# A change to a kernel

A Trainium2 kernel in raw Bass. Each change is traced through the code before it is run; then its result is given, and at the end why.

## The inputs

From the reference program:

~~~python
kernel_name = 'mk_xattn_ffn_d2_seqx_r8_44d623'
~~~

The reference program's inputs, by name, type and shape:

~~~text
x: float32 [32, 128, 128]
ctx_1024: float32 [32, 120, 128]
L0_xattn_fm_w: float32 [8, 8]
L0_xattn_fm_b: float32 [8]
L0_xattn_fc_w: float32 [128, 256]
L0_xattn_fc_b: float32 [128]
L0_ffn_w_red: float32 [128, 16]
L0_ffn_wg: float32 [8, 16]
L0_ffn_w1: float32 [8, 128, 512]
L0_ffn_b1: float32 [8, 512]
L0_ffn_w2: float32 [8, 512, 128]
L0_ffn_b2: float32 [8, 128]
L1_xattn_ln_g: float32 [128]
L1_xattn_ln_b: float32 [128]
L1_xattn_cln_g: float32 [128]
L1_xattn_cln_b: float32 [128]
L1_xattn_Wq: float32 [128, 1024]
L1_xattn_Wkv: float32 [128, 128]
L1_xattn_Wo: float32 [1024, 128]
L1_xattn_Wff1: float32 [128, 1024]
L1_xattn_Wff2: float32 [512, 128]
L1_ffn_router_w: float32 [8, 128]
L1_ffn_w1: float32 [8, 128, 512]
L1_ffn_w2: float32 [8, 512, 128]
~~~

## The kernel

This version passes the check below. Parts that the changes do not touch are left out, as marked.

~~~python
from contextlib import ExitStack
import concourse.bass as bass
from concourse import mybir
F32 = mybir.dt.float32
BF16 = mybir.dt.bfloat16
U32 = mybir.dt.uint32
I32 = mybir.dt.int32
ALU = mybir.AluOpType
ACT = mybir.ActivationFunctionType
AX = mybir.AxisListType.X
B = 32
S = 128
D = 128
C = 120
H = 16
E = 8
F = 512
FC = F // 128
G = 4
HD0 = 8
# ... lines 21 to 28 stand in the diff
K_SIGN = K_SEL1 + (H // 2) * C
K_SCOL = K_SIGN + 512
K_IOTA8 = K_SCOL + 1
K_EOFF = K_IOTA8 + E
# ... lines 33 to 39 stand in the diff
    eng.wait_ge(sem, n)
def steps(eng, begin, first, last, end, unroll, body):
    for i in range(begin, first):
        body(i, i % unroll)
    with eng.Fori(first, last + 2 - unroll, unroll) as i:
        for u in range(unroll):
            body(i + u if u else i, (first + u) % unroll)
    for i in range(last + 1, end + 1):
        body(i, i % unroll)
def alone(eng, tick, *waits):
    if all(isinstance(n, int) for _, n in waits):
        for sem, n in waits:
            reached(eng, sem, n)
        return
    for sem, n in waits:
        reached(eng, sem, n)
    eng.sem_inc(tick[eng.engine.name], 1)
def at_step(i, n):
    return isinstance(i, int) and i == n
def inside(i, shift, n=B):
    return not isinstance(i, int) or 0 <= i + shift < n
def build(nc, A):
    ctx = ExitStack()
    with ctx:
        def sb(name, shape, dt=F32):
            return ctx.enter_context(nc.sbuf_tensor(name, shape, dt))
# ... lines 66 to 74 stand in the diff
        wz = sb("wz", [D, G, 128])
        wv0 = sb("wv0", [D, 128])
# ... lines 77 to 82 left out
        wgn = sb("wgn", [E, 16])
        wgT = sb("wgT", [16, E])
        wsq = sb("wsq", [E, 4])
        halves = sb("halves", [128, 2])
        router = [sb(f"router{n}", [D, E]) for n in range(2)]
        w1 = sb("w1", [D, E, F])
        w2 = sb("w2", [128, E, FC, D])
# ... lines 90 to 101 left out
        trib = sb("trib", [128, 128], BF16)
# ... lines 103 to 123 stand in the diff
        rst = sb("rst", [128, 2, 4])
# ... lines 125 to 129 left out
        qf = sb("qf", [128, 2, 1024])
# ... lines 131 to 142 left out
        on = sb("on", [128, 1024])
# ... lines 144 to 150 stand in the diff
        topi = sb("topi", [128, 8], U32)
# ... lines 152 to 154 left out
        junk = sb("junk", [128, 8])
# ... lines 156 to 163 stand in the diff
        hT = sb("hT", [128, 2, F])
        yo = sb("yo", [128, 4, D])
        ld_cst, ld_x0, ld_x, ld_w0, ld_moe0 = (sem(n) for n in ("ld_cst", "ld_x0", "ld_x", "ld_w0", "ld_moe0"))
        ld_w1, ld_moe1 = sem("ld_w1"), sem("ld_moe1")
        made = sem("made")
        tick = {"DVE": sem("tick_vector"), "Pool": sem("tick_gpsimd")}
        made_p = sem("made_p")
        made_t = sem("made_t")
        made_z = sem("made_z")
        with nc.Block() as block:
            @block.sync
            def _(sp):
                sp.dma_start(cst[:], A["cst"]).then_inc(ld_cst, 16)
                sp.dma_start(x[:, 0:2, :], A["x"][:, 0:2, :]).then_inc(ld_x0, 16)
                sp.dma_start(cx[:, 0:2, :], A["cx"][:, 0:2, :]).then_inc(ld_x0, 16)
                sp.dma_start(x[:, 2:B, :], A["x"][:, 2:B, :]).then_inc(ld_x, 16)
                sp.dma_start(cx[:, 2:B, :], A["cx"][:, 2:B, :]).then_inc(ld_x, 16)
                sp.dma_start(w1[:], A["w1_0"]).then_inc(ld_moe0, 16)
                sp.dma_start(w2[:], A["w2_0"]).then_inc(ld_moe0, 16)
                sp.dma_start(b2[:], A["b2"].partition_broadcast(128)).then_inc(ld_moe0, 16)
            @block.scalar
            def _(act):
                for dst, src in ((wz[:], A["wz"]), (zbias[:], A["zb"]), (vbias[:], A["vb"].partition_broadcast(128)),
                                 (fcw[:], A["fcw"]), (fcb[:], A["fcb"].partition_broadcast(128)),
                                 (wred[:], A["wred"]), (wg[:], A["wg"])):
                    act.dma_start(dst, src).then_inc(ld_w0, 16)
                for dst, src in ((wq[:], A["wq"]), (wk2[:, 0, :], A["wk"]), (wk2[:, 1, :], A["wk"]), (wv1[:], A["wv"]),
                                 (wo[:], A["wo"]), (wf1[:], A["wf1"]), (wf2[:], A["wf2"]), (lnp[:], A["lnp"]),
                                 (router[1][:], A["router"])):
# ... lines 193 to 199 stand in the diff
                v.memset(v0[:, :, :, 16:17], 1.0).then_inc(made, 1)
                v.memset(v1[:, :, HD1:HD1 + 1], 1.0).then_inc(made, 1)
                v.wait_ge(ld_cst, 16)
                v.tensor_copy(identb[:], ident).then_inc(made, 1)
                v.tensor_copy(trib[:], cst[:, K_TRI:K_TRI + 128]).then_inc(made, 1)
                v.tensor_copy(oneb[:], cst[:, K_ONE:K_ONE + 128]).then_inc(made, 1)
                for j in range(4):
                    v.tensor_scalar(sel0[:, j, :], cst[:, K_SEL0:K_SEL0 + G * C], cst[:, K_QUART + j:K_QUART + j + 1],
                                    None, ALU.mult).then_inc(made, 1)
                v.tensor_copy(sel1[:].rearrange("p a b -> p (a b)"), cst[:, K_SEL1:K_SEL1 + 8 * C]).then_inc(made, 1)
                v.tensor_copy(base[:], cst[:, K_EOFF:K_EOFF + E]).then_inc(made, 1)
                v.wait_ge(ld_w0, 112)
# ... lines 212 to 227 stand in the diff
                v.wait_ge(made_t, 2)
                v.tensor_copy(router[0][:], bank[1][:, 0:E]).then_inc(made, 1)
# ... lines 230 to 242 stand in the diff
            chain = sems["chain"]
            K = sems["K"]
# ... lines 245 to 247 left out
            if part == 0:
                v.tensor_copy(lgs[:], logits).then_inc(chain, 1)
# ... lines 250 to 268 left out
            else:
                n = 6 if layer == 0 else 8
                v.tensor_tensor(pos[:], ranks, base[:], ALU.add).then_inc(chain, 1)
                after(n + 1)
                v.tensor_tensor_reduce(junk2[:], pos[:], hot[:, 0, :], 1.0, 0.0, ALU.mult, ALU.add,
                                       slf[:, 0:1]).then_inc(chain, 1)
                if layer == 1:
                    v.tensor_tensor_reduce(junk[:], pos[:], hot[:, 1, :], 1.0, 0.0, ALU.mult, ALU.add,
                                           slf[:, 1:2]).then_inc(chain, 1)
# ... lines 278 to 284 stand in the diff
             "x_stat", "x_rstd", "x_norm", "tf_done", "tf_out", "zq_done", "zk_done", "zv_done", "q_exp",
             "k_exp", "vz_done", "v_exp", "q_cast", "xpb_done"))
        (sm_done, max_done, mt_done, mt_out, st_done, p_exp, pv_done, rec_done, on_done, ot_done, ot_out,
         fc_done, x1_done) = (sem("a_" + n) for n in (
             "sm_done", "max_done", "mt_done", "mt_out", "st_done", "p_exp", "pv_done", "rec_done", "on_done",
             "ot_done", "ot_out", "fc_done", "x1_done"))
        (xr_stat, xr_rstd, xr_norm, tr_done, tr_out, lg_done, rk_done, chain, gexp) = (sem("a_" + n) for n in (
# ... lines 292 to 299 stand in the diff
                mtp = bank[3][:, 0:64].bitcast(BF16)
                def body(i, p):
# ... lines 302 to 322 left out
                        st(1)
# ... lines 324 to 330 stand in the diff
                        for c in range(2):
                            mm = pe.transpose(bank[6][:, 128 * c:128 * c + 128], on[:, 128 * c:128 * c + 128], ident)
# ... lines 333 to 395 left out
            def _(act):
                def body(i, p):
# ... lines 398 to 449 left out
            def _(v):
                def body(i, p):
                    q = 1 - p
                    if inside(i, -1):
                        v.wait_ge(pv_done, 4 * i)
                        o = bank[7][:, 0:H * 17].rearrange("p (h e) -> p h e", e=17)
                        v.reciprocal(rec[:].rearrange("p (h e) -> p h e", e=1), o[:, :, 16:17]).then_inc(rec_done, 1)
                        v.wait_ge(rec_done, i)
                        v.tensor_tensor(on[:, 0:256].rearrange("p (h e) -> p h e", e=16), o[:, :, 0:16],
                                        rec[:].rearrange("p (h e) -> p h e", e=1).broadcast_to([128, H, 16]),
                                        ALU.mult).then_inc(on_done, 1)
                    if inside(i, -2):
# ... lines 462 to 473 stand in the diff
                        v.bn_stats(st6[:, 0, :], xi).then_inc(x_stat, 1)
                        alone(v, tick, (x_stat, 2 * (i + 3) + 1))
                        v.bn_aggr(mv[:, q, :], st6[:, 0, :]).then_inc(x_stat, 1)
                    if inside(i, -2):
                        v.wait_ge(lg_done, i - 1)
# ... lines 479 to 513 left out
            def _(pool):
                def body(i, p):
# ... lines 516 to 532 left out
                    if inside(i, 0):
                        reached(pool, x1_done, i - 1)
                        pool.tensor_tensor(xpb[:, p, :], x[:, bass.ds(i, 1), :].rearrange("p b d -> p (b d)"),
                                           fcb[:], ALU.add).then_inc(xpb_done, 1)
                    if inside(i, -1):
                        alone(pool, tick, (xr_stat, 2 * i))
                        pool.tensor_scalar(rstt[:, 1:2], mv1[:, q, 1:2], EPS, None, ALU.add).then_inc(xr_rstd, 1)
# ... lines 540 to 553 stand in the diff
                @block.vector
                def _(v):
                    count = [0]
                    def step(ins):
                        count[0] += 1
                        ins.then_inc(tab, 1)
                        v.wait_ge(tab, count[0])
# ... lines 561 to 566 stand in the diff
                    step(v.tensor_copy(tint[:], n))
                    step(v.tensor_scalar(tint[:], tint[:], 7, None, ALU.arith_shift_right))
# ... lines 569 to 573 left out
                    ex, row, s1 = (trow[:, k, 0:NT] for k in range(3))
                    step(v.memset(ex, 0.0))
                    step(v.tensor_scalar(row, t, 128.0, None, ALU.mult))
                    for e in range(E):
                        step(v.scalar_tensor_tensor(out=ex, in0=t, scalar=cum[0:1, e:e + 1], in1=ex,
                                                    op0=ALU.is_ge, op1=ALU.add))
                        step(v.tensor_scalar(s1, t, cum[0:1, e:e + 1], dd[0:1, e:e + 1], ALU.is_ge, ALU.mult))
# ... lines 581 to 601 stand in the diff
                    else:
# ... lines 603 to 606 left out
                if layer == 0:
                    @block.sync
                    def _(sp):
                        sp.dma_start(b1, A["b1"].partition_broadcast(128)).then_inc(ld_moe0, 16)
                else:
                    @block.scalar
                    def _(act):
# ... lines 614 to 624 stand in the diff
                            pool.wait_ge(scat[q], 8 * B)
                    else:
                        for q in range(2):
                            pool.wait_ge(scat2[q], 16 * B)
        table_and_pads(0, NT0, "t0_")
        def experts(layer, NT, tag):
# ... lines 631 to 636 stand in the diff
            ld = (ld_moe0, 64) if layer == 0 else (ld_moe1, 32)
            with nc.Block() as block:
# ... lines 639 to 647 stand in the diff
                            load(1, 1)
                        if inside(t, 4, NT):
                            load(t + 4, k)
                    steps(sp, -2, 5, last - 4, NT, 4, body)
# ... lines 652 to 662 stand in the diff
                @block.tensor
                def _(pe):
                    def body(t, k):
                        p = k % 2
                        if inside(t, 2, NT):
# ... lines 668 to 674 stand in the diff
                            e = pe.value_load(etab[0:1, bass.ds(t + 1, 1)], min_val=0, max_val=E - 1)
                            reached(pe, (hb_done if layer == 0 else g_done), t)
# ... lines 677 to 698 left out
                def _(act):
                    def body(t, k):
                        p = k % 2
                        if inside(t, 2, NT):
                            act.wait_ge(t_done, t + 3)
                            reached(act, h_done, t + 1)
                            act.activation(xtT[:, p, :], bank[6 + p][:, 0:128], ACT.Copy).then_inc(t_out, 1)
                        if inside(t, 1, NT):
                            reached(act, ht_done, t)
                            if layer == 0:
                                act.wait_ge(hb_done, t + 2)
                                act.activation(hg[:, 1 - p, :], hb[:, 1 - p, :], ACT.Gelu).then_inc(g_done, 1)
                            else:
                                act.wait_ge(h_done, t + 2)
                                act.activation(hg[:, 1 - p, :], bank[1 - p][:, :], ACT.Gelu).then_inc(g_done, 1)
                    steps(act, -2, 5, last, NT, 4, body)
                @block.vector
                def _(v):
                    def body(t, k):
                        p = k % 2
                        if inside(t, 1, NT) and layer == 0:
                            if at_step(t, -1):
                                v.wait_ge(ld_moe0, 64)
                            e = v.value_load(etab[0:1, bass.ds(t + 1, 1)], min_val=0, max_val=E - 1)
                            reached(v, g_done, t)
                            v.wait_ge(h_done, t + 2)
                            v.tensor_tensor(hb[:, 1 - p, :], bank[1 - p][:, :],
                                            shared[:, bass.ds(e * F, F)],
                                            ALU.add).then_inc(hb_done, 1)
                        if inside(t, -1, NT):
                            if layer == 0:
                                e = v.value_load(etab[0:1, bass.ds(t - 1, 1)], min_val=0, max_val=E - 1)
                            v.wait_ge(y_done, t)
                            k1 = (k - 1) % 4
                            if inside(t, -5, NT):
                                v.wait_ge(y_out[k1], 4 * (t - 1 - k1))
                            if layer == 0:
                                v.tensor_tensor(yo[:, k1, :], bank[5 - p][:, 0:D],
                                                b2[:].rearrange("p e d -> p (e d)")[:, bass.ds(e * D, D)],
                                                ALU.add).then_inc(y_sb, 1)
                            else:
                                v.tensor_copy(yo[:, k1, :], bank[5 - p][:, 0:D]).then_inc(y_sb, 1)
                        if inside(t, 0, NT):
                            v.wait_ge(ht_done, t + 1)
                            reached(v, y_done, t - 1)
                            v.tensor_copy(hT[:, p, :], bank[2 + p][:, :]).then_inc(ht_out, 1)
# ... lines 745 to 753 stand in the diff
             "kv_done", "kv_out", "q_cast"))
        q_out_v = sem("b_q_out_v")
        (sm_done, max_done, mt_done, mt_out, st_done, p_exp, pv_done, rec_done, on_done, ot_done, ot_out,
         ff_done, g_tanh, s_step, x3_done, acc_done) = (sem("b_" + n) for n in (
# ... lines 758 to 774 stand in the diff
                def body(i, p):
# ... lines 776 to 826 left out
                    if inside(i, -1):
# ... lines 828 to 834 stand in the diff
                        reached(pe, kv_out, 3 * (i + 2))
                        pe.transpose(bank[7][:, 0:128], xn[:, p, :], ident)
                        pe.transpose(bank[7][:, 128:128 + C], cn[:, p, :], ident[0:C, 0:C]).then_inc(tf_done, 1)
# ... lines 838 to 896 left out
            def _(act):
                def body(i, p):
# ... lines 899 to 926 left out
                    if inside(i, 2):
                        act.wait_ge(q_done, 2 * i + 5)
                        act.activation(qf[:, p, 0:512], bank[4][:, :], ACT.Copy).then_inc(q_out, 1)
                        act.wait_ge(kv_done, i + 3)
# ... lines 931 to 936 stand in the diff
            def _(v):
                def body(i, p):
# ... lines 939 to 951 left out
                    if inside(i, -2):
                        v.wait_ge(acc_done, i - 1)
                        xo = x[:, bass.ds(i - 2, 1), :].rearrange("p b d -> p (b d)")
                        v.tensor_tensor(xo, bank[6][:, 0:D], xo, ALU.add).then_inc(x3_done, 1)
                        alone(v, tick, (x3_done, i - 1))
                        v.bn_stats(st6[:, 1, :], xo).then_inc(xr_stat, 1)
                        alone(v, tick, (xr_stat, 2 * (i - 2) + 1))
                        v.bn_aggr(mv1[:, p, :], st6[:, 1, :]).then_inc(xr_stat, 1)
# ... lines 960 to 967 stand in the diff
                        v.bn_stats(st6[:, 0, :], xi).then_inc(x_stat, 1)
# ... lines 969 to 972 left out
                    if inside(i, -2):
# ... lines 974 to 981 stand in the diff
                    if inside(i, 0):
                        v.wait_ge(g_tanh, i + 1)
                        v.scalar_tensor_tensor(out=sg[:], in0=sg[:], scalar=1.0, in1=bank[4][:, :], op0=ALU.add,
                                               op1=ALU.mult).then_inc(s_step, 1)
# ... lines 986 to 1017 left out
                    if inside(i, 2):
                        v.wait_ge(q_done, 2 * i + 6)
                        v.tensor_copy(qf[:, p, 512:1024], bank[5][:, :]).then_inc(q_out_v, 1)
# ... lines 1021 to 1037 stand in the diff
                        pool.wait_ge(xr_rstd, 2 * (i - 2) + 1)
                        pool.tensor_tensor(rst[:, p, 1:2], rstt[:, 1:2], halves[:, 0:1], ALU.pow).then_inc(xr_rstd, 1)
                    if inside(i, 1):
                        reached(pool, sm_done, 4 * (i + 1))
                        alone(pool, tick, (q_out, i + 2))
                        pool.tensor_copy(qb[:, 0, 0:512], qf[:, q, 0:512]).then_inc(q_cast, 1)
                    if inside(i, 3):
                        alone(pool, tick, (x_stat, 2 * (i + 3) + 2), (c_stat, 2 * (i + 3) + 2))
                        pool.tensor_scalar(rstt[:, 0:1], mv[:, q, 1:2], 1.0 + EPS, EPS * EPS, ALU.mult,
                                           ALU.add).then_inc(x_rstd, 1)
                        pool.tensor_scalar(rstt[0:C, 2:3], mvc[0:C, q, 1:2], EPS, None, ALU.add).then_inc(x_rstd, 1)
                        pool.wait_ge(x_rstd, 4 * (i + 3) + 2)
                        pool.tensor_tensor(rst[:, q, 0:1], rstt[:, 0:1], halves[:, 0:1], ALU.pow).then_inc(x_rstd, 1)
                        pool.tensor_tensor(rst[0:C, q, 2:3], rstt[0:C, 2:3], halves[0:C, 0:1],
                                           ALU.pow).then_inc(x_rstd, 1)
# ... lines 1053 to 1107 stand in the diff
    k[:, K_ID:K_ID + 128] = np.eye(128)
    k[:, K_TRI:K_TRI + 128] = r[:, None] < r[None, :]
# ... lines 1110 to 1116 left out
    k[:, K_IOTA8:K_IOTA8 + E] = np.arange(E)
    k[:, K_EOFF:K_EOFF + E] = np.arange(E) * REGION
# ... lines 1119 to 1124 stand in the diff
           L1_xattn_cln_b, L1_xattn_Wq, L1_xattn_Wkv, L1_xattn_Wo, L1_xattn_Wff1, L1_xattn_Wff2,
           L1_ffn_router_w, L1_ffn_w1, L1_ffn_w2):
# ... lines 1127 to 1140 left out
    arrays = dict(
        cst=shape_constants(np), x=n(x).transpose(1, 0, 2), cx=n(ctx_1024).transpose(1, 0, 2), wz=wz, zb=zb,
# ... lines 1143 to 1151 left out
    A = {k[3:]: nc.dram_tensor(k, a.shape, mybir.dt.from_np(a.dtype), kind="ExternalInput").ap()
         for k, a in arrays.items()}
    A["out"] = nc.dram_tensor("out_x", (S, B, D), F32, kind="ExternalOutput").ap()
# ... lines 1155 to 1157 left out
~~~

## The check

Each version is built for the chip and then run in the instruction-level simulator with its race detector on. The run must end, and the outputs must be finite and agree with the reference within bounds. A version can fail by a data race, a semaphore race, a deadlock, NaN or inf, wrong values, a read of memory that it has not written, or a refusal by the build. The simulator fills memory that was never written with NaN and refuses most reads of bytes that still belong to an earlier tile.

## Change 1, to the kernel above

~~~diff
--- before.py
+++ after.py
@@ -21,8 +21,11 @@
 HD1 = 64
 EPS = 1e-5
 OFF = -200.0
+ROW = D + 1
+PITCH = 144
 REGION = B * S + 128
 DUMMY = E * REGION
+PADS = E + E - 1
 NT0 = B + E - 1
 NT1 = 2 * B + E - 1
 K_ID, K_TRI, K_ONE, K_SEL0, K_SEL1 = 0, 128, 256, 384, 384 + G * C
@@ -33,7 +36,9 @@
 K_PART = K_EOFF + E
 K_TILE = K_PART + 1
 K_QUART = K_TILE + NT1 + 1
-K_N = K_QUART + 4
+K_BACK = K_QUART + 4
+K_PAD = K_BACK + 2 * B
+K_N = K_PAD + 2 * PADS
 def reached(eng, sem, n):
     if isinstance(n, int) and n <= 0:
         return
@@ -66,9 +71,9 @@
         def sem(name):
             return ctx.enter_context(nc.semaphore(name))
         bank = [ctx.enter_context(nc.psum_tensor(f"bank{n}", [128, 512], F32)) for n in range(8)]
-        xs = [nc.dram_tensor(f"sorted{n}", (DUMMY + 128, D), F32, kind="Internal").ap() for n in range(2)]
-        ys = [nc.dram_tensor(f"expert_out{n}", (NT * 128, D), F32, kind="Internal").ap()
-              for n, NT in enumerate((NT0, NT1))]
+        xs = [nc.dram_tensor(f"sorted{n}", (DUMMY + (E - 1) * 128, PITCH), F32, kind="Internal").ap() for n in range(2)]
+        ys = [nc.dram_tensor(f"expert_out{n}", ((1 + n) * B * S + PADS * 128, D), F32, kind="Internal").ap()
+              for n in range(2)]
         cst = sb("cst", [128, K_N])
         x = sb("x_sb", [S, B, D])
         cx = sb("cx", [C, B, D])
@@ -103,21 +108,17 @@
         oneb = sb("oneb", [128, 128], BF16)
         sel0 = sb("sel0", [128, 4, G * C], BF16)
         sel1 = sb("sel1", [128, 8, C], BF16)
-        zero = sb("zero", [128, D])
         ident = cst[:, K_ID:K_ID + 128]
         base = sb("base", [128, E])
-        slot = sb("slot", [128, B, 2], U32)
         slotp = sb("slotp", [128, 2, 2], U32)
         gsum = sb("gsum", [128, B])
         gate = sb("gate", [128, 2, B])
         padidx = sb("padidx", [128, E], U32)
-        tcnt = sb("tcnt", [128, 6, E])
+        tcnt = sb("tcnt", [128, 4, E])
         tint = sb("tint", [128, E], I32)
         trow = sb("trow", [1, 3, NT1])
         etab = sb("etab", [1, NT1 + 8], I32)
         rtab = sb("rtab", [1, NT1 + 8], I32)
-        slotf = sb("slotf", [128, B, 2])
-        slott = sb("slott", [128, 2, B, 2])
         mv = sb("mv", [128, 2, 2])
         mvc = sb("mvc", [128, 2, 2])
         st6 = sb("st6", [128, 3, 6])
@@ -144,7 +145,7 @@
         oT = sb("oT", [128, 1024])
         sg = sb("sg", [128, F])
         sgo = sb("sgo", [128, 2, F])
-        xr = sb("xr", [128, 2, D])
+        xr = sb("xr", [128, 2, 2, ROW])
         xrT = sb("xrT", [128, 128])
         lgs = sb("lgs", [128, 8])
         top = sb("top", [128, 8])
@@ -156,8 +157,9 @@
         junk2 = sb("junk2", [128, 8])
         slf = sb("slf", [128, 2])
         negm = sb("negm", [128, 1])
-        yg = sb("yg", [128, 2, 2, D])
-        xt = sb("xt", [128, 4, D])
+        yg = sb("yg", [128, 2, D])
+        xt = sb("xt", [128, 4, ROW])
+        back = sb("back", [128, 4], U32)
         xtT = sb("xtT", [128, 2, 128])
         hb = sb("hb", [128, 2, F])
         hg = sb("hg", [128, 2, F])
@@ -193,7 +195,6 @@
                     act.dma_start(dst, src).then_inc(ld_w1, 16)
             @block.vector
             def _(v):
-                v.memset(zero[:], 0.0).then_inc(made, 1)
                 v.memset(mx[:], 0.0).then_inc(made, 1)
                 v.memset(halves[:, 0:1], -0.5).then_inc(made, 1)
                 v.memset(halves[:, 1:2], 0.5).then_inc(made, 1)
@@ -212,16 +213,16 @@
                 v.tensor_tensor(wz[:].rearrange("p g c -> p (g c)"), wz[:].rearrange("p g c -> p (g c)"),
                                 cst[:, K_SIGN:K_SIGN + 512], ALU.mult).then_inc(made, 1)
                 v.tensor_tensor(zbias[:], zbias[:], cst[:, K_SCOL:K_SCOL + 1], ALU.mult).then_inc(made, 1)
-                v.wait_ge(made, 17)
+                v.wait_ge(made, 16)
                 v.tensor_copy(wv0[:].rearrange("p (g j e) -> p g j e", g=G, j=4),
                               wz[:].rearrange("p g (j e) -> p g j e", j=4)[:, :, :, 0:HD0]).then_inc(made, 1)
                 v.tensor_tensor_reduce(wgn[:], wg[:], wg[:], 1.0, 0.0, ALU.mult, ALU.add,
                                        wsq[:, 0:1]).then_inc(made, 1)
                 v.wait_ge(made_p, 1)
                 v.tensor_scalar(wsq[:, 2:3], wsq[:, 1:2], 1e-4, None, ALU.max).then_inc(made, 1)
+                v.wait_ge(made, 19)
+                v.reciprocal(wsq[:, 3:4], wsq[:, 2:3]).then_inc(made, 1)
                 v.wait_ge(made, 20)
-                v.reciprocal(wsq[:, 3:4], wsq[:, 2:3]).then_inc(made, 1)
-                v.wait_ge(made, 21)
                 v.tensor_scalar(wgn[:], wg[:], wsq[:, 3:4], None, ALU.mult).then_inc(made, 1)
                 v.wait_ge(made_t, 1)
                 v.tensor_copy(wgT[:], bank[0][0:16, 0:E]).then_inc(made, 1)
@@ -230,13 +231,13 @@
             @block.gpsimd
             def _(pool):
                 pool.memset(kz, 0.0).then_inc(made_z, 1)
-                pool.wait_ge(made, 19)
+                pool.wait_ge(made, 18)
                 pool.tensor_tensor(wsq[:, 1:2], wsq[:, 0:1], halves[0:E, 1:2], ALU.pow).then_inc(made_p, 1)
             @block.tensor
             def _(pe):
+                pe.wait_ge(made, 21)
+                pe.transpose(bank[0][0:16, 0:E], wgn[:], ident[0:E, 0:E]).then_inc(made_t, 1)
                 pe.wait_ge(made, 22)
-                pe.transpose(bank[0][0:16, 0:E], wgn[:], ident[0:E, 0:E]).then_inc(made_t, 1)
-                pe.wait_ge(made, 23)
                 pe.matmul(bank[1][:, 0:E], wred[:], wgT[:], start=True, stop=True).then_inc(made_t, 1)
         def route(layer, v, p, b, sems, part):
             logits, ranks, totals = sems["logits"], sems["ranks"], sems["totals"]
@@ -278,7 +279,6 @@
                 v.tensor_tensor(base[:], base[:], totals, ALU.add).then_inc(chain, 1)
                 n += 3 + layer
                 after(n)
-                reached(v, sems["kept"], b - 1)
                 v.tensor_copy(slotp[:, p, 0:1 + layer], slf[:, 0:1 + layer]).then_inc(chain, 1)
         (x_stat, x_rstd, x_norm, tf_done, tf_out, zq_done, zk_done, zv_done, q_exp, k_exp, vz_done, v_exp,
          q_cast, xpb_done) = (sem("a_" + n) for n in (
@@ -292,8 +292,8 @@
             "xr_stat", "xr_rstd", "xr_norm", "tr_done", "tr_out", "lg_done", "rk_done", "chain", "gexp"))
         scat = [sem(f"a_scat{p}") for p in range(2)]
         c_copy = sem("a_c_copy")
-        kept0 = sem("a_kept")
-        ROUTE0 = dict(logits=bank[0][:, 0:E], ranks=bank[2][:, 0:E], totals=bank[2][:, 64:64 + E], chain=chain, kept=kept0, K=10)
+        back0, back1 = sem("a_back"), sem("b_back")
+        ROUTE0 = dict(logits=bank[0][:, 0:E], ranks=bank[2][:, 0:E], totals=bank[2][:, 64:64 + E], chain=chain, K=10)
         with nc.Block() as block:
             @block.tensor
             def _(pe):
@@ -324,7 +324,7 @@
                     if inside(i, -2):
                         pe.wait_ge(xr_norm, i - 1)
                         pe.wait_ge(q_exp, nxt + 1)
-                        pe.transpose(bank[6][:, 256:384], xr[:, p, :], ident).then_inc(tr_done, 1)
+                        pe.transpose(bank[6][:, 256:384], xr[:, p, 0, 0:D], ident).then_inc(tr_done, 1)
                     if inside(i, -1):
                         pe.wait_ge(q_exp, nxt + 1)
                         pe.wait_ge(on_done, i)
@@ -462,12 +462,12 @@
                         v.wait_ge(xr_rstd, 2 * (i - 1))
                         if inside(i, -4):
                             v.wait_ge(scat[p], 8 * (i - 2 - p))
-                        v.tensor_scalar(xr[:, p, :], x[:, bass.ds(i - 2, 1), :].rearrange("p b d -> p (b d)"),
+                        v.tensor_scalar(xr[:, p, 0, 0:D], x[:, bass.ds(i - 2, 1), :].rearrange("p b d -> p (b d)"),
                                         mv1[:, p, 0:1], rst[:, p, 1:2], ALU.subtract, ALU.mult).then_inc(xr_norm, 1)
                     if inside(i, 3):
                         if at_step(i, -3):
                             v.wait_ge(ld_x0, 32)
-                            v.wait_ge(made, 24)
+                            v.wait_ge(made, 23)
                         elif at_step(i, -1):
                             v.wait_ge(ld_x, 32)
                         xi = x[:, bass.ds(i + 3, 1), :].rearrange("p b d -> p (b d)")
@@ -540,14 +540,16 @@
                         pool.wait_ge(xr_rstd, 2 * i - 1)
                         pool.tensor_tensor(rst[:, q, 1:2], rstt[:, 1:2], halves[:, 0:1], ALU.pow).then_inc(xr_rstd, 1)
                     if inside(i, -2):
-                        alone(pool, tick, (chain, 10 * (i - 1)))
-                        pool.tensor_copy(slot[:, bass.ds(i - 2, 1), 0:1].rearrange("p a b -> p (a b)"),
-                                         slotp[:, p, 0:1]).then_inc(kept0, 1)
+                        alone(pool, tick, (xr_norm, i - 1))
+                        pool.tensor_copy(xr[:, p, 0, D:ROW].bitcast(U32),
+                                         cst[:, bass.ds(K_BACK + 2 * (i - 2), 1)]).then_inc(back0, 1)
+                        alone(pool, tick, (chain, 10 * (i - 1)), (back0, i - 1))
                         pool.indirect_dma_start(xs[0], bass.IndirectOffsetOnAxis(ap=slotp[:, p, 0:1], axis=0),
-                                                xr[:, p, :], None).then_inc(scat[p], 16)
+                                                xr[:, p, 0, :], None).then_inc(scat[p], 16)
                 steps(pool, -3, 5, 28, B + 1, 2, body)
         def table_and_pads(layer, NT, tag):
-            tab, pads = sem(tag + "tab"), sem(tag + "pads")
+            tab, pads, pad_zero = sem(tag + "tab"), sem(tag + "pads"), sem(tag + "pad_zero")
+            pad = qf[:].rearrange("p a b -> p (a b)")[:, 0:PADS * ROW].rearrange("p (k a) -> p k a", a=ROW)
             gt = sem(tag + "gates")
             ge = sem(tag + "gate_exp")
             with nc.Block() as block:
@@ -561,6 +563,9 @@
                     n, tl, cum, dd = (tcnt[:, k, :] for k in range(4))
                     step(v.tensor_scalar(pos[:], base[:], cst[:, K_PART:K_PART + 1], None, ALU.add))
                     step(v.tensor_copy(padidx[:], pos[:]))
+                    v.wait_ge(pad_zero, 1)
+                    step(v.tensor_copy(pad[:, :, D:ROW].bitcast(U32).rearrange("p k a -> p (k a)"),
+                                       cst[:, K_PAD + layer * PADS:K_PAD + (layer + 1) * PADS]))
                     v.memset(junk[:], 1.0).then_inc(gt, 1)
                     step(v.tensor_tensor(n, base[:], cst[:, K_EOFF:K_EOFF + E], ALU.subtract))
                     step(v.tensor_scalar(n, n, 127.0, None, ALU.add))
@@ -581,21 +586,7 @@
                         step(v.tensor_tensor(row, row, s1, ALU.add))
                     step(v.tensor_scalar(s1, ex, float(E - 1), None, ALU.min))
                     step(v.tensor_copy(etab[:, 0:NT], s1))
-                    step(v.tensor_scalar(s1, row, float(DUMMY), None, ALU.min))
-                    step(v.tensor_copy(rtab[:, 0:NT], s1))
-                    dl, diff = tcnt[:, 4, :], tcnt[:, 5, :]
-                    step(v.tensor_tensor(dl, cum, tl, ALU.subtract))
-                    step(v.scalar_tensor_tensor(out=dl, in0=dl, scalar=128.0, in1=cst[:, K_EOFF:K_EOFF + E],
-                                                op0=ALU.mult, op1=ALU.subtract))
-                    step(v.tensor_tensor(diff[:, 1:E], dl[:, 1:E], dl[:, 0:E - 1], ALU.subtract))
-                    part = slice(0, 1 + layer)
-                    step(v.tensor_copy(slotf[:, :, part], slot[:, :, part]))
-                    step(v.tensor_copy(slott[:, 1, :, part], slotf[:, :, part]))
-                    for e in range(1, E):
-                        step(v.tensor_scalar(slott[:, 0, :, part], slotf[:, :, part], float(e * REGION),
-                                             diff[:, e:e + 1], ALU.is_ge, ALU.mult))
-                        step(v.tensor_tensor(slott[:, 1, :, part], slott[:, 1, :, part], slott[:, 0, :, part], ALU.add))
-                    step(v.tensor_copy(slot[:, :, part], slott[:, 1, :, part]))
+                    step(v.tensor_copy(rtab[:, 0:NT], row))
                     step(v.tensor_copy(base[:], cst[:, K_EOFF:K_EOFF + E]))
                     if layer == 0:
                         step(v.reciprocal(gate[:, 0, :], gsum[:]))
@@ -614,11 +605,13 @@
                         act.activation(gate[:, 1, :], gsum[:], ACT.Exp).then_inc(ge, 1)
                 @block.gpsimd
                 def _(pool):
-                    pool.dma_start(xs[layer][DUMMY:DUMMY + 128, :], zero[:]).then_inc(pads, 16)
-                    pool.wait_ge(tab, 2)
+                    pool.memset(pad, 0.0).then_inc(pad_zero, 1)
+                    pool.wait_ge(tab, 3)
+                    pool.dma_start(xs[layer][DUMMY:DUMMY + (E - 1) * 128, 0:ROW].rearrange("(k s) a -> s k a", s=128),
+                                   pad[:, E:PADS, :]).then_inc(pads, 16)
                     for e in range(E):
                         pool.indirect_dma_start(xs[layer], bass.IndirectOffsetOnAxis(ap=padidx[:, e:e + 1], axis=0),
-                                                zero[:], None).then_inc(pads, 16)
+                                                pad[:, e, :], None).then_inc(pads, 16)
                     pool.wait_ge(pads, 16 * (E + 1))
                     if layer == 0:
                         for q in range(2):
@@ -631,6 +624,7 @@
             last = NT - 3
             x_in = [sem(f"{tag}x_in{k}") for k in range(4)]
             y_out = [sem(f"{tag}y_out{k}") for k in range(4)]
+            back_out = sem(tag + "back_out")
             (t_done, t_out, h_done, hb_done, g_done, ht_done, ht_out, y_done, y_sb) = (
                 sem(tag + n) for n in ("t_done", "t_out", "h_done", "hb_done", "g_done", "ht_done", "ht_out",
                                        "y_done", "y_sb"))
@@ -639,9 +633,10 @@
                 @block.sync
                 def _(sp):
                     def load(t, k):
-                        r = sp.value_load(rtab[0:1, bass.ds(t, 1)], min_val=0, max_val=DUMMY)
+                        r = sp.value_load(rtab[0:1, bass.ds(t, 1)], min_val=0, max_val=DUMMY + (E - 2) * 128)
                         reached(sp, t_done, t - 3)
-                        sp.dma_start(xt[:, k, :], xs[layer][bass.ds(r, 128), :]).then_inc(x_in[k], 16)
+                        reached(sp, back_out, t - 3)
+                        sp.dma_start(xt[:, k, :], xs[layer][bass.ds(r, 128), 0:ROW]).then_inc(x_in[k], 16)
                     def body(t, k):
                         if at_step(t, -2):
                             load(0, 0)
@@ -652,11 +647,18 @@
                 @block.gpsimd
                 def _(pool):
                     def body(t, k):
+                        k1 = (k - 1) % 4
+                        if inside(t, 1, NT):
+                            k1 = (k + 1) % 4
+                            if inside(t, -3, NT):
+                                pool.wait_ge(y_out[k1], 4 * (t + 1 - k1))
+                            alone(pool, tick, (t_done, t + 2))
+                            pool.tensor_copy(back[:, k1:k1 + 1], xt[:, k1, D:ROW].bitcast(U32)).then_inc(back_out, 1)
                         if inside(t, -1, NT):
                             k1 = (k - 1) % 4
-                            pool.wait_ge(y_sb, t)
-                            pool.dma_start(ys[layer][bass.ds((t - 1) * 128, 128), :],
-                                           yo[:, k1, :]).then_inc(y_out[k1], 16)
+                            alone(pool, tick, (y_sb, t), (back_out, t))
+                            pool.indirect_dma_start(ys[layer], bass.IndirectOffsetOnAxis(ap=back[:, k1:k1 + 1], axis=0),
+                                                    yo[:, k1, :], None).then_inc(y_out[k1], 16)
                     steps(pool, -2, 5, last, NT, 4, body)
                     for k in range(4):
                         pool.wait_ge(y_out[k], 16 * len(range(k, NT, 4)))
@@ -668,7 +670,7 @@
                             k2 = (k + 2) % 4
                             pe.wait_ge(x_in[k2], 4 * (t + 2 - k2) + 16)
                             reached(pe, t_out, t + 1)
-                            pe.transpose(bank[6 + p][:, 0:128], xt[:, k2, :], ident).then_inc(t_done, 1)
+                            pe.transpose(bank[6 + p][:, 0:128], xt[:, k2, 0:D], ident).then_inc(t_done, 1)
                         if inside(t, 1, NT):
                             if at_step(t, -1):
                                 pe.wait_ge(*ld)
@@ -745,9 +747,7 @@
                     steps(v, -2, 5, last, NT, 4, body)
         experts(0, NT0, "e0_")
         scat2 = [sem(f"b_scat{p}") for p in range(2)]
-        gidx = sb("gidx", [128, 2, 2], U32)
-        gi_done, gi2_done = sem("gi_done"), sem("gi2_done")
-        gath = [sem(f"b_gath{p}") for p in range(2)]
+        y_in = [sem(f"b_y_in{p}") for p in range(2)]
         (x2_done, x_stat, c_stat, x_rstd, x_norm, c_norm, tf_done, tf_out, q_done, q_out, kv_done, kv_out,
          q_cast) = (sem("b_" + n) for n in (
              "x2_done", "x_stat", "c_stat", "x_rstd", "x_norm", "c_norm", "tf_done", "tf_out", "q_done", "q_out",
@@ -758,17 +758,22 @@
              "sm_done", "max_done", "mt_done", "mt_out", "st_done", "p_exp", "pv_done", "rec_done", "on_done",
              "ot_done", "ot_out", "ff_done", "g_tanh", "s_step", "x3_done", "acc_done"))
         ot_out_v = sem("b_ot_out_v")
-        (xr_stat, xr_rstd, xr_norm, tr_done, tr_out, lg_done, rk_done, chain) = (sem("b_" + n) for n in (
-            "xr_stat", "xr_rstd", "xr_norm", "tr_done", "tr_out", "lg_done", "rk_done", "chain"))
+        (xr_stat, xr_rstd, xr_norm, xr_copy, tr_done, tr_out, lg_done, rk_done, chain) = (sem("b_" + n) for n in (
+            "xr_stat", "xr_rstd", "xr_norm", "xr_copy", "tr_done", "tr_out", "lg_done", "rk_done", "chain"))
         K1 = 13
-        kept1 = sem("b_kept")
         ROUTE1 = dict(logits=bank[7][:, 0:E], ranks=bank[7][:, 128:128 + E],
-                      totals=bank[7][:, 256:256 + E], chain=chain, kept=kept1, K=K1)
+                      totals=bank[7][:, 256:256 + E], chain=chain, K=K1)
         with nc.Block() as block:
             @block.sync
             def _(sp):
-                sp.dma_start(w1[:], A["w1_1"]).then_inc(ld_moe1, 16)
-                sp.dma_start(w2[:], A["w2_1"]).then_inc(ld_moe1, 16)
+                def load(b, p):
+                    reached(sp, x2_done, b - 1)
+                    sp.dma_start(yg[:, p, :], ys[0][bass.ds(b * S, S), :]).then_inc(y_in[p], 16)
+                load(0, 0)
+                load(1, 1)
+                with sp.Fori(2, B - 1, 2) as b:
+                    load(b, 0)
+                    load(b + 1, 1)
             @block.tensor
             def _(pe):
                 mtp = bank[3][:, 0:64].bitcast(BF16)
@@ -828,7 +833,7 @@
                         pe.wait_ge(ot_out_v, i)
                     if inside(i, -2):
                         pe.wait_ge(xr_norm, i - 1)
-                        pe.transpose(bank[7][:, 256:384], xr[:, p, :], ident).then_inc(tr_done, 1)
+                        pe.transpose(bank[7][:, 256:384], xr[:, p, 0, 0:D], ident).then_inc(tr_done, 1)
                     if inside(i, 2):
                         pe.wait_ge(x_norm, i + 3)
                         pe.wait_ge(c_norm, i + 3)
@@ -931,6 +936,8 @@
                         act.activation(kf[:, p, 0:C], bank[7][:, 0:C], ACT.Copy).then_inc(kv_out, 1)
                         act.activation(kb[:, 0, 0:C], bank[7][:, 0:C], ACT.Copy).then_inc(kv_out, 1)
                         act.activation(v1[:, p, 0:HD1], bank[7][0:C, 128:128 + HD1], ACT.Copy).then_inc(kv_out, 1)
+                act.dma_start(w1[:], A["w1_1"]).then_inc(ld_moe1, 16)
+                act.dma_start(w2[:], A["w2_1"]).then_inc(ld_moe1, 16)
                 act.wait_ge(ld_w1, 144)
                 steps(act, -3, 5, 28, B + 1, 2, body)
             @block.vector
@@ -960,8 +967,8 @@
                     if inside(i, 3):
                         xi = x[:, bass.ds(i + 3, 1), :].rearrange("p b d -> p (b d)")
                         ci = cx[:, bass.ds(i + 3, 1), :].rearrange("p b d -> p (b d)")
-                        v.wait_ge(gath[q], 8 * (i + 3 - q) + 16)
-                        v.scalar_tensor_tensor(out=xi, in0=yg[:, q, 0, :], scalar=gate[:, 0, bass.ds(i + 3, 1)],
+                        v.wait_ge(y_in[q], 8 * (i + 3 - q) + 16)
+                        v.scalar_tensor_tensor(out=xi, in0=yg[:, q, :], scalar=gate[:, 0, bass.ds(i + 3, 1)],
                                                in1=xi, op0=ALU.mult, op1=ALU.add).then_inc(x2_done, 1)
                         v.bn_stats(st6[0:C, 2, :], ci).then_inc(c_stat, 1)
                         alone(v, tick, (x2_done, i + 4))
@@ -974,8 +981,10 @@
                         v.wait_ge(xr_rstd, 2 * (i - 1))
                         if inside(i, -4):
                             v.wait_ge(scat2[p], 16 * (i - 2 - p))
-                        v.tensor_scalar(xr[:, p, :], x[:, bass.ds(i - 2, 1), :].rearrange("p b d -> p (b d)"),
+                        v.tensor_scalar(xr[:, p, 0, 0:D], x[:, bass.ds(i - 2, 1), :].rearrange("p b d -> p (b d)"),
                                         mv1[:, p, 0:1], rst[:, p, 1:2], ALU.subtract, ALU.mult).then_inc(xr_norm, 1)
+                        v.wait_ge(xr_norm, i - 1)
+                        v.tensor_copy(xr[:, p, 1, 0:D], xr[:, p, 0, 0:D]).then_inc(xr_copy, 1)
                     if inside(i, -1):
                         v.wait_ge(ot_done, 2 * i)
                         v.tensor_copy(oT[:, 512:1024], bank[7][:, :]).then_inc(ot_out_v, 1)
@@ -1021,17 +1030,8 @@
                 steps(v, -3, 5, 28, B + 1, 2, body)
             @block.gpsimd
             def _(pool):
-                def gather(b, p):
-                    pool.tensor_copy(gidx[:, p, 0:1], slot[:, bass.ds(b, 1), 0:1].rearrange(
-                        "p a b -> p (a b)")).then_inc(gi_done, 1)
-                    alone(pool, tick, (gi_done, b + 1))
-                    pool.indirect_dma_start(yg[:, p, 0, :], None, ys[0], bass.IndirectOffsetOnAxis(
-                        ap=gidx[:, p, 0:1], axis=0)).then_inc(gath[p], 16)
                 def body(i, p):
                     q = 1 - p
-                    if at_step(i, -3):
-                        gather(0, 0)
-                        gather(1, 1)
                     if inside(i, -2):
                         alone(pool, tick, (xr_stat, 2 * (i - 1)))
                         pool.tensor_scalar(rstt[:, 1:2], mv1[:, p, 1:2], EPS, None, ALU.add).then_inc(xr_rstd, 1)
@@ -1053,55 +1053,51 @@
                     if inside(i, 1):
                         alone(pool, tick, (q_out_v, i + 2))
                         pool.tensor_copy(qb[:, 0, 512:1024], qf[:, q, 512:1024]).then_inc(q_cast, 1)
-                    if inside(i, 5):
-                        pool.wait_ge(x2_done, i + 4)
-                        gather(i + 5, q)
-                    if inside(i, -2):
-                        alone(pool, tick, (chain, K1 * (i - 1)))
-                        pool.tensor_copy(slot[:, bass.ds(i - 2, 1), :].rearrange("p a b -> p (a b)"),
-                                         slotp[:, p, :]).then_inc(kept1, 1)
+                    if inside(i, -2):
+                        alone(pool, tick, (xr_copy, i - 1))
+                        pool.tensor_copy(xr[:, p, :, D:ROW].bitcast(U32).rearrange("p a b -> p (a b)"),
+                                         cst[:, bass.ds(K_BACK + 2 * (i - 2), 2)]).then_inc(back1, 1)
+                        alone(pool, tick, (chain, K1 * (i - 1)), (back1, i - 1))
                         for n in range(2):
                             pool.indirect_dma_start(xs[1], bass.IndirectOffsetOnAxis(ap=slotp[:, p, n:n + 1], axis=0),
-                                                    xr[:, p, :], None).then_inc(scat2[p], 16)
-                steps(pool, -3, 5, 26, B + 1, 2, body)
+                                                    xr[:, p, n, :], None).then_inc(scat2[p], 16)
+                steps(pool, -3, 5, 28, B + 1, 2, body)
         table_and_pads(1, NT1, "t1_")
         experts(1, NT1, "e1_")
-        gath2 = [sem(f"c_gath{p}") for p in range(2)]
-        o_step, o_store = sem("o_step"), sem("o_store")
+        CH = 4
+        y1 = w1[:].rearrange("p e f -> p (e f)").rearrange("p (b d) -> p b d", d=D)
+        y2 = w2[:].rearrange("p e c d -> p (e c) d")
+        y_in = [sem(f"c_y_in{n}") for n in range(B // CH)]
+        first, second, o_store = sem("c_first"), sem("c_second"), sem("o_store")
         with nc.Block() as block:
-            @block.gpsimd
-            def _(pool):
-                def body(b, p):
-                    alone(pool, tick, (o_step, 2 * b - 2))
-                    pool.tensor_copy(gidx[:, p, :], slot[:, bass.ds(b, 1), :].rearrange(
-                        "p a b -> p (a b)")).then_inc(gi2_done, 1)
-                    alone(pool, tick, (gi2_done, b + 1))
-                    for n in range(2):
-                        pool.indirect_dma_start(yg[:, p, n, :], None, ys[1], bass.IndirectOffsetOnAxis(
-                            ap=gidx[:, p, n:n + 1], axis=0)).then_inc(gath2[p], 16)
-                body(0, 0)
-                body(1, 1)
-                with pool.Fori(2, B - 1, 2) as b:
-                    body(b, 0)
-                    body(b + 1, 1)
+            def load(eng, n, y, row0):
+                src = ys[1][row0 + n * CH * S:row0 + (n + 1) * CH * S, :]
+                eng.dma_start(y[:, n * CH:(n + 1) * CH, :],
+                              src.rearrange("(b s) d -> s b d", s=S)).then_inc(y_in[n], 16)
+            @block.scalar
+            def _(act):
+                for n in range(B // CH):
+                    load(act, n, y2, B * S)
             @block.vector
             def _(v):
-                with v.Fori(0, B - 1, 2) as b0:
-                    for p in range(2):
-                        b = b0 + p if p else b0
-                        xi = x[:, bass.ds(b, 1), :].rearrange("p b d -> p (b d)")
-                        v.wait_ge(gath2[p], 16 * b0 + 32)
-                        v.scalar_tensor_tensor(out=xi, in0=yg[:, p, 0, :], scalar=gate[:, 0, bass.ds(b, 1)], in1=xi,
-                                               op0=ALU.mult, op1=ALU.add).then_inc(o_step, 1)
-                        v.wait_ge(o_step, 2 * b + 1)
-                        v.scalar_tensor_tensor(out=xi, in0=yg[:, p, 1, :], scalar=gate[:, 1, bass.ds(b, 1)], in1=xi,
-                                               op0=ALU.mult, op1=ALU.add).then_inc(o_step, 1)
+                for n in range(B // CH):
+                    v.wait_ge(y_in[n], 32)
+                    for b in range(n * CH, (n + 1) * CH):
+                        v.scalar_tensor_tensor(out=x[:, b, :], in0=y1[:, b, :], scalar=gate[:, 0, b:b + 1],
+                                               in1=x[:, b, :], op0=ALU.mult, op1=ALU.add).then_inc(first, 1)
+                    v.wait_ge(first, (n + 1) * CH)
+                    for b in range(n * CH, (n + 1) * CH):
+                        v.scalar_tensor_tensor(out=x[:, b, :], in0=y2[:, b, :], scalar=gate[:, 1, b:b + 1],
+                                               in1=x[:, b, :], op0=ALU.mult, op1=ALU.add).then_inc(second, 1)
             @block.sync
             def _(sp):
-                for n in range(8):
-                    sp.wait_ge(o_step, 8 * n + 8)
-                    sp.dma_start(A["out"][:, 4 * n:4 * n + 4, :], x[:, 4 * n:4 * n + 4, :]).then_inc(o_store, 16)
-                sp.wait_ge(o_store, 128)
+                for n in range(B // CH):
+                    load(sp, n, y1, 0)
+                for n in range(B // CH):
+                    sp.wait_ge(second, (n + 1) * CH)
+                    sp.dma_start(A["out"][:, n * CH:(n + 1) * CH, :],
+                                 x[:, n * CH:(n + 1) * CH, :]).then_inc(o_store, 16)
+                sp.wait_ge(o_store, 16 * (B // CH))
 def shape_constants(np):
     k = np.zeros((128, K_N), np.float32)
     r = np.arange(128)
@@ -1119,6 +1115,8 @@
     k[:, K_PART] = r
     k[:, K_TILE:K_TILE + NT1 + 1] = np.arange(NT1 + 1)
     k[:, K_QUART:K_QUART + 4] = r[:, None] // 32 == np.arange(4)
+    k[:, K_BACK:K_BACK + 2 * B] = r[:, None] + (S * np.arange(B)[:, None] + [0, B * S]).reshape(-1)
+    k[:, K_PAD:K_PAD + 2 * PADS] = r[:, None] + (np.array([[1], [2]]) * B * S + 128 * np.arange(PADS)).reshape(-1)
     return k
 def kernel(x, ctx_1024, L0_xattn_fm_w, L0_xattn_fm_b, L0_xattn_fc_w, L0_xattn_fc_b, L0_ffn_w_red, L0_ffn_wg,
            L0_ffn_w1, L0_ffn_b1, L0_ffn_w2, L0_ffn_b2, L1_xattn_ln_g, L1_xattn_ln_b, L1_xattn_cln_g,
~~~

### Trace

1. The diff, in order.
- Constants: ROW=129, PITCH=144, PADS=15; `cst` gains K_BACK (64 columns) and K_PAD (30).
- `xs` has row pitch 144 and 7·128 dummy rows; `ys` is now indexed by token, with pad rows behind.
- SBUF: `zero`, `slot`, `slotf`, `slott` go; `tcnt` and `yg` shrink; `xr` is [128,2,2,129], `xt` is [128,4,129], `back` is new.
- `made` counts drop by one.
- `route` loses its wait on `kept`.
- Phase A: pool writes an index column into `xr` (`back0`), then scatters.
- Table: `pad` is a view of `qf`, with `pad_zero`; the slot remapping goes; `rtab` takes `row` unclamped.
- Experts: `back_out`, index copy, scatter into `ys`.
- Phase B: SP loads `yg` (`y_in`), ACT loads w1/w2, `xr_copy`, `back1`, pool loop bound 28.
- Final block: `y1`/`y2` over w1/w2, 8 `y_in` semaphores, `first`/`second`.

2. `made` count. mx, two halves, v0 and v1 give 5; identb, trib and oneb 8; sel0 12; sel1 13; base 14; wz 15; zbias 16. `wait_ge(made, 16)` fits. wv0 is 17 and wgn 18, pool's wait. wsq[2] is 19, the reciprocal 20, wgn 21 (PE), wgT 22 (PE), router0 23. Every printed wait matches.

3. Index tables. K_BACK column 2b+n is r+128b+4096n. K_PAD for layer 0 is 4096+128k+r, at most 4096+1919; `ys[0]` has 4096+1920 rows. Layer 1 starts at 8192 with 8192+1920 rows. All values stay below 2^24, so fp32-to-U32 conversion is exact. The bits travel in an fp32 tile only through DMA and a U32-viewed copy; PE reads columns 0:D only.

4. Does the unclamped `row` run off `xs`? Past the last real tile, `row` should be DUMMY+128(t−T), where T is the number of real tiles. The lines that make `dd` are left out, but the old clamp at DUMMY and the region scheme agree with this. T≥32 for layer 0 and t≤38, so the excess is at most 6·128, equal to `(E - 2) * 128`; layer 1 has T≥64, t≤70, again 6. `xs` holds 7 dummy tiles. All are written by `pad[:, E:PADS, :]`, and partial tiles are covered by `padidx` rows base..base+127. Columns 129..143 are never written, but loads take `0:ROW`.

5. `pad` in `qf`: 15·129=1935 of 2048 floats. Pool memsets it (pad_zero=1); Vector waits, writes the index column as its third `step`; pool waits `tab` 3. The pads semaphore gets 9 DMAs and pool waits 16·9 before the block ends, so phase B's writes to `qf` come after. Can `b1`, loaded in the same block, lie in `qf`? It is E·F=4096 floats, larger than `qf`. No clash. The view `"p k a -> p (k a)"` merges a 15-count step-129 dim with a size-1 dim, a regular pattern [129,15]; element start is 4-byte aligned.

6. Phase A. At i=2, Vector writes xr[:,0,0,0:128], xr_norm=1; pool waits 1, writes column 128, back0=1, waits chain 10 and back0 1, scatters. The back0 wait matters because the Trainium skill says under GPSIMD dispatch that consecutive Pool instructions are no barrier between cores; it is present. At i=4, slot 0 again: Vector waits scat[0]≥8·2=16, batch 0's scatter. Pool's new column write follows xr_norm=3, hence that wait too. At i=33, xr_norm 32 is reached by the same body.

7. Removed `kept` wait: may Vector overwrite `slotp[:, p]` early? The only remaining reader is the scatter, and Vector has already waited scat[p] for batch b−2 in the same iteration, before writing `slotp` for b. Layer 1 waits 16·(i−2−p), two DMAs each: closed.

8. Scatter row stride. The destination is `xs[0]` of shape [rows,144], the source 129 elements per partition. If the offset multiplies the destination's row pitch and the count comes from the source, row r gets 0..128. The Trainium skill does not say how the builder treats unequal widths. The printed lines consistently need pitch 144, since the direct load uses it; this stays the open risk.

9. Experts, `back`. At t=−1, k=3, k1=0: t_done≥1, copy tile 0's indices, back_out=1. At t=1: copies tile 2, then waits y_sb≥1 and back_out≥1, scatters tile 0 from slot 0. At t=3: k1=0, wait y_out[0]≥4·4=16, the scatter of tile 0 issued at t=1; then tile 4's indices overwrite slot 0. At t=7, 4·8=32, tiles 0 and 4. The last copy is at t=NT−2, last scatter at t=NT. No wait precedes its increment.

10. `xt` reuse: load(4) waits t_done≥1 and back_out≥1, so both readers of slot 0 are done. Does a cycle arise? The copy for tile t+1 at pool step t needs its load, which needs the copy of tile t−3, done at step t−4. PE's transpose there needs no scatter that pool has yet to issue at that step. No cycle is seen in the printed lines.

11. Are scatter destinations unique? Each token-choice index is in one slot; pad indices are distinct by e and row. The DMA page warns about repeated destinations within one DMA; none repeat here, nor between concurrent scatters. Tail waits `16 * len(range(k, NT, 4))` complete all `ys` writes before readers.

12. Phase B loads. load(0,0), load(1,1), then load(2,0) waits x2_done≥1. Vector at i=−3 (q=0) waits y_in[0]≥16; at i=−1, b=2, waits 32; at b=31, q=1, waits 8·30+16=256, 16 loads. Only one load per slot semaphore is in flight, since the next follows consumption. Fori(2,31,2) ends at 30/31.

13. Pool lost its x2_done wait. Anything relying on it? Its `alone(... (x_stat, 2*(i+3)+2) ...)` is reached only after Vector's x2_done i+4, so the order survives. Bound 28 gives i+3=31 at most within the loop, and i−4≥1 at its start.

14. `xr` second copy: Vector waits xr_norm i−1, copies, increments xr_copy; pool waits xr_copy, writes two index words from columns 2b and 2b+1, waits back1 and chain, scatters n=0,1. Reuse is under scat2, waited before the first write. ACT's w1/w2 loads come in the block after layer 0's experts and PE waits ld_moe1 32.

15. Final block. `y1` is 32·128=4096 floats, exactly w1; `y2` likewise. Each y_in[n] gets two DMAs and only the full 32 is waited. Vector does the four first sums, waits `first`≥4(n+1), then the second sums on the same x; SP stores at second≥4(n+1) and ends at 16·8=128. Row 0 pairs with gate 0, row B·S with gate 1.

16. Space: about 2.6 KB per partition leaves and about 1.45 KB comes, so the total shrinks. Visible semaphores number about 155, below the 256 on the core, of which some are reserved.

17. Weighing. No fault was found in the printed lines. The riskiest access is the 129-wide scatter into 144-pitch rows, open as to the builder. The next is `back` slot reuse, closed by `pool.wait_ge(y_out[k1], 4 * (t + 1 - k1))`. The forecast is a pass.

Verdict before the run: it passes the check (chance of passing: 79 in 100).

### Result

The version passed the check.

## Why change 1 passed

A near version failed with a data race:

~~~text
RaceCondition: Single-core race (core 0)
WRITE(expert_out0) without proper synchronization with prior op WRITE(expert_out0) that updates e0_y_out1 to 48, but this WRITE only waited on e0_y_out1 >= 32. Both are SDMA packets (numbered per (queue, engine) ring, over the whole run, in the order their producers registered them): prior is packet #50 on SWDGE queue 0 (qPoolDynamic) engine 8; current is packet #51 on SWDGE queue 0 (qPoolDynamic) engine 8: same ring (engine 8), but no packet from #50 up to (not including) #51 carries DMB or WB, and a bit on the later packet itself orders nothing before it. Remedy: DMB or WB on the earlier pac [cut]
[cut]
~~~

From that version to this one (the hunks that bear on the fault; 6 others are left out):

~~~diff
--- before.py
+++ after.py
@@ -26,4 +26,5 @@
 REGION = B * S + 128
 DUMMY = E * REGION
+PADS = E + E - 1
 NT0 = B + E - 1
 NT1 = 2 * B + E - 1
@@ -38,5 +39,5 @@
 K_BACK = K_QUART + 4
 K_PAD = K_BACK + 2 * B
-K_N = K_PAD + 2
+K_N = K_PAD + 2 * PADS
 def reached(eng, sem, n):
     if isinstance(n, int) and n <= 0:
@@ -71,6 +72,6 @@
             return ctx.enter_context(nc.semaphore(name))
         bank = [ctx.enter_context(nc.psum_tensor(f"bank{n}", [128, 512], F32)) for n in range(8)]
-        xs = [nc.dram_tensor(f"sorted{n}", (DUMMY + 128, PITCH), F32, kind="Internal").ap() for n in range(2)]
-        ys = [nc.dram_tensor(f"expert_out{n}", ((1 + n) * B * S + 128, D), F32, kind="Internal").ap()
+        xs = [nc.dram_tensor(f"sorted{n}", (DUMMY + (E - 1) * 128, PITCH), F32, kind="Internal").ap() for n in range(2)]
+        ys = [nc.dram_tensor(f"expert_out{n}", ((1 + n) * B * S + PADS * 128, D), F32, kind="Internal").ap()
               for n in range(2)]
         cst = sb("cst", [128, K_N])
@@ -550,5 +549,6 @@
                 steps(pool, -3, 5, 28, B + 1, 2, body)
         def table_and_pads(layer, NT, tag):
-            tab, pads = sem(tag + "tab"), sem(tag + "pads")
+            tab, pads, pad_zero = sem(tag + "tab"), sem(tag + "pads"), sem(tag + "pad_zero")
+            pad = qf[:].rearrange("p a b -> p (a b)")[:, 0:PADS * ROW].rearrange("p (k a) -> p k a", a=ROW)
             gt = sem(tag + "gates")
             ge = sem(tag + "gate_exp")
@@ -564,5 +564,7 @@
                     step(v.tensor_scalar(pos[:], base[:], cst[:, K_PART:K_PART + 1], None, ALU.add))
                     step(v.tensor_copy(padidx[:], pos[:]))
-                    step(v.tensor_copy(padrow[:, D:ROW].bitcast(U32), cst[:, K_PAD + layer:K_PAD + layer + 1]))
+                    v.wait_ge(pad_zero, 1)
+                    step(v.tensor_copy(pad[:, :, D:ROW].bitcast(U32).rearrange("p k a -> p (k a)"),
+                                       cst[:, K_PAD + layer * PADS:K_PAD + (layer + 1) * PADS]))
                     v.memset(junk[:], 1.0).then_inc(gt, 1)
                     step(v.tensor_tensor(n, base[:], cst[:, K_EOFF:K_EOFF + E], ALU.subtract))
@@ -585,6 +587,5 @@
                     step(v.tensor_scalar(s1, ex, float(E - 1), None, ALU.min))
                     step(v.tensor_copy(etab[:, 0:NT], s1))
-                    step(v.tensor_scalar(s1, row, float(DUMMY), None, ALU.min))
-                    step(v.tensor_copy(rtab[:, 0:NT], s1))
+                    step(v.tensor_copy(rtab[:, 0:NT], row))
                     step(v.tensor_copy(base[:], cst[:, K_EOFF:K_EOFF + E]))
                     if layer == 0:
@@ -605,9 +606,11 @@
                 @block.gpsimd
                 def _(pool):
+                    pool.memset(pad, 0.0).then_inc(pad_zero, 1)
                     pool.wait_ge(tab, 3)
-                    pool.dma_start(xs[layer][DUMMY:DUMMY + 128, 0:ROW], padrow[:]).then_inc(pads, 16)
+                    pool.dma_start(xs[layer][DUMMY:DUMMY + (E - 1) * 128, 0:ROW].rearrange("(k s) a -> s k a", s=128),
+                                   pad[:, E:PADS, :]).then_inc(pads, 16)
                     for e in range(E):
                         pool.indirect_dma_start(xs[layer], bass.IndirectOffsetOnAxis(ap=padidx[:, e:e + 1], axis=0),
-                                                padrow[:], None).then_inc(pads, 16)
+                                                pad[:, e, :], None).then_inc(pads, 16)
                     pool.wait_ge(pads, 16 * (E + 1))
                     if layer == 0:
@@ -631,5 +634,5 @@
                 def _(sp):
                     def load(t, k):
-                        r = sp.value_load(rtab[0:1, bass.ds(t, 1)], min_val=0, max_val=DUMMY)
+                        r = sp.value_load(rtab[0:1, bass.ds(t, 1)], min_val=0, max_val=DUMMY + (E - 2) * 128)
                         reached(sp, t_done, t - 3)
                         reached(sp, back_out, t - 3)
@@ -1114,5 +1117,5 @@
     k[:, K_QUART:K_QUART + 4] = r[:, None] // 32 == np.arange(4)
     k[:, K_BACK:K_BACK + 2 * B] = r[:, None] + (S * np.arange(B)[:, None] + [0, B * S]).reshape(-1)
-    k[:, K_PAD:K_PAD + 2] = r[:, None] + [B * S, 2 * B * S]
+    k[:, K_PAD:K_PAD + 2 * PADS] = r[:, None] + (np.array([[1], [2]]) * B * S + 128 * np.arange(PADS)).reshape(-1)
     return k
 def kernel(x, ctx_1024, L0_xattn_fm_w, L0_xattn_fm_b, L0_xattn_fc_w, L0_xattn_fc_b, L0_ffn_w_red, L0_ffn_wg,
~~~

The easiest place to break is the expert scatter into `ys`, because scatters from different `y_out` slots are in flight together. Pool waits only for the slot it is about to reuse. The Trainium skill's DMA page says two DMAs on one queue are not ordered, so with no wait between them their destinations must be disjoint.

`K_PAD` gives each of the `PADS` = 15 blocks its own 128 rows behind the tokens: eight expert tails through `pad[:, e, :]`, seven dummy tiles through `pad[:, E:PADS, :]`. Leaving `row` unclamped sends each dummy tile to its own block.

The near version had one `padrow` carrying `[B * S, 2 * B * S]` plus the partition, and clamped `row` to DUMMY. All pads of a layer therefore shared 128 rows of `ys`. Its message names two writes of `expert_out0`, the prior one raising `e0_y_out1` to 48, with only 32 waited. By the code that is tile 9's scatter, issued at t=10. The later one is likely tile 10's, at t=11; `e0_y_out1` >= 48 is waited only at t=12. Both tiles likely held pad rows. The rule comes from the message, and the skill page agrees.

On a chip. No chip run of this version is shown, and a pass in the simulator leaves that open.

The trace in hindsight. Step 11 decided it: pad indices "distinct by e and row", with no repeat "between concurrent scatters"; step 4 supplies the unclamped dummy tiles and step 3 the 15 blocks. The final ranking passes over this risk and names the 129-wide scatter and `back` reuse instead. The pass settles, for the simulator, step 8's doubt about 129 elements into a pitch of 144. Step 4 rests on left-out lines for `dd`, step 7 on the left-out calls of `route`, and step 16's semaphore total is an estimate.

To carry over. When a gather becomes a scatter whose row indices travel with the data, check that padding rows also have distinct destinations across every scatter that may be in flight together, dummy tiles included.
